# A change to a kernel

A Trainium2 kernel in raw Bass. Each change is traced through the code before it is run; then its result is given, and at the end why.

## The inputs

From the reference program:

~~~python
kernel_name = 'mk_cond_seq_d2_seqx_r4_4821d2'
~~~

The reference program's inputs, by name, type and shape:

~~~text
x: float32 [8, 512, 256]
cond_256: float32 [8, 64]
L0_cond_norm_w: float32 [256, 64]
L0_cond_up_w: float32 [2048, 256]
L0_cond_down_w: float32 [256, 1024]
L1_cond_attn_gamma_w: float32 [256, 64]
L1_cond_attn_beta_w: float32 [256, 64]
L1_cond_W_q: float32 [256, 256]
L1_cond_W_k: float32 [256, 256]
L1_cond_W_v: float32 [256, 256]
L1_cond_W_o: float32 [256, 256]
L1_cond_attn_alpha_w: float32 [256, 64]
L1_cond_ffn_gamma_w: float32 [256, 64]
L1_cond_ffn_beta_w: float32 [256, 64]
L1_cond_gate_w: float32 [1024, 256]
L1_cond_hidden_w: float32 [1024, 256]
L1_cond_out_w: float32 [256, 1024]
L1_cond_out_b: float32 [256]
L1_cond_ffn_alpha_w: float32 [256, 64]
~~~

## The kernel

This version passes the check below. Parts that the changes do not touch are left out, as marked.

~~~python
import concourse.bass as bass
from concourse import mybir
from contextlib import ExitStack
def cond_seq_kernel(nc, x_tok, xT, condT, vec_wT, up_wT, down_wT, wqT, wkT, wvT, woT, gate_wT, hidden_wT,
                    out_wT, out_b, out):
    f32 = mybir.dt.float32
    f32r = mybir.dt.float32r
    bf16 = mybir.dt.bfloat16
    ALU = mybir.AluOpType
    ACT = mybir.ActivationFunctionType
    AX = mybir.AxisListType
    P = 128
    B = condT.shape[1]
    C = condT.shape[0]
    D = vec_wT.shape[2]
    KD = D // P
    S = xT.shape[0] * P // B
    T = S // P
# ... lines 19 to 21 left out
    HD = 16
    G = 4
    J = 4
    GP = G // 2
# ... lines 26 to 29 left out
    PARTS = ((0, 0), (0, 1), (1, 0))
    ROWS = 3 * HD
    SROWS = ROWS + 2
    ctx = ExitStack()
    with ctx:
        def sb(stack, name, shape, dt=f32, side="left"):
            return stack.enter_context(nc.sbuf_tensor(name, shape, dt, side=side))
        def sem(name):
            return ctx.enter_context(nc.semaphore(name))
# ... lines 39 to 46 left out
        par = sb(ctx, "par", [P, B, 5 * KD])
        SCALE0, AGAM, ABET, FGAM, FBET = (KD * n for n in range(5))
# ... lines 49 to 57 left out
        wo = [sb(ctx, f"wo{i}", [P, GP, D], f32r) for i in range(2)]
        x_in = sb(ctx, "x_in", [P, T, KD, P])
# ... lines 60 to 96 left out
        par_ready = sem("par_ready")
# ... lines 98 to 147 left out
        pair_full = [sem("bank_a_full"), sem("bank_b_full")]
        pair_free = [sem("bank_a_free"), sem("bank_b_free")]
        q_in_high = sem("q_in_high")
        q_in_low = sem("q_in_low")
        f_in_high = sem("f_in_high")
        f_in_low = sem("f_in_low")
# ... lines 154 to 163 left out
        pv_done = sem("pv_done")
        o_read = sem("o_read")
        norm_steps = sem("norm_steps")
        on_done = sem("on_done")
        on_high = sem("on_high")
        on_low = sem("on_low")
        x2_done = [sem(f"x2_done{m}") for m in range(2)]
        square3_done = sem("square3_done")
        ms3_done = sem("ms3_done")
        rstd3_done = sem("rstd3_done")
        xn3_done = sem("xn3_done")
        x2_biased = sem("x2_biased")
        tanh_done = sem("tanh_done")
        prod_high = sem("prod_high")
        prod_low = sem("prod_low")
        y_done = sem("y_done")
        y_stored = [sem(f"y_stored{m}") for m in range(2)]
# ... lines 181 to 184 left out
        CREDIT2 = {pair_free[0]: 1, pair_free[1]: 1, raw_read: 1, exp_done: 1, pv_done: 2, o_read: 1, on_low: 1,
                   shift_loaded: 1, prod_low: 1, q_in_low: 1, f_in_low: 2,
                   x2_done[0]: 1, x2_done[1]: 1, y_done: 2, y_stored[0]: 1, y_stored[1]: 1}
        def credited(s, value):
            return value + CREDIT1.get(s, CREDIT2.get(s, 0))
# ... lines 190 to 235 left out
        def act_tile(act, n):
# ... lines 237 to 252 left out
            if live(n, 0):
                b = n // T
                act.wait_ge(par_ready, 1)
                act.wait_ge(xk_loaded[n % 2], (n // 2 + 1) * 16)
                act.wait_ge(x_split, credited(x_split, n))
                for k in range(KD):
                    last = nc.scalar.activation(xs[:, k, :], xk[:, n % 2, k, :], ACT.Copy,
                                                scale=par[:, b, SCALE0 + k:SCALE0 + k + 1])
                last.then_inc(x_scaled, 1)
# ... lines 262 to 265 left out
            if live(n, STORE):
                m = n - STORE
                b = m // T
                act.wait_ge(par_ready, 2)
# ... lines 270 to 272 left out
                for k in range(KD):
                    last = nc.scalar.activation(xa[:, m % 2, k, :], xn_bank[:, k * P:(k + 1) * P], ACT.Identity,
                                                scale=par[:, b, AGAM + k:AGAM + k + 1],
                                                bias=par[:, b, ABET + k:ABET + k + 1])
                last.then_inc(xa_done, 1)
# ... lines 278 to 301 left out
        def pe_tile(pe, n):
            def up(j, part, bank, col, free, full):
# ... lines 304 to 308 left out
                for i, (a, w, k) in enumerate(steps):
                    last = nc.tensor.matmul(bank[j][:], xs_part[a][:, m % 2, k, :],
                                            up_w[w][:, k, col + j * W:col + (j + 1) * W],
                                            start=(i == 0), stop=(i == len(steps) - 1))
                last.then_inc(full, 1)
# ... lines 314 to 323 left out
            if live(n, DOWN):
# ... lines 325 to 329 left out
                for k in range(KF):
                    last = nc.tensor.matmul(down_bank[:, 0:D], qT[:, m % 2, k, :], down_q[:, k, :],
                                            start=(k == 0), stop=(k == KF - 1))
                last.then_inc(down_done, 1)
            if live(n, STORE):
# ... lines 335 to 337 left out
                for k in range(KD):
                    last = nc.tensor.transpose(xn_bank[:, k * P:(k + 1) * P], xn[:, k * P:(k + 1) * P], ident[:])
                last.then_inc(xn_transposed, 1)
# ... lines 341 to 343 left out
        def dve_tile(dve, n):
            if live(n, 0):
# ... lines 346 to 351 left out
                nc.vector.tensor_scalar(ms[:], ss[:], 1.0 / D, EPS, ALU.mult, ALU.add).then_inc(ms_done, 1)
# ... lines 353 to 366 left out
            if live(n, DOWN):
# ... lines 368 to 374 left out
                nc.vector.scalar_tensor_tensor(x1t[:, m % T, :], down_bank[:, 0:D], dequant[:, m % 2:m % 2 + 1],
                                               xt[:, m % (T + 1), :], ALU.mult, ALU.add).then_inc(x1_done, 1)
            if live(n, NORM):
# ... lines 378 to 380 left out
                nc.vector.tensor_scalar(ms2[:], ss2[:], 1.0 / D, EPS, ALU.mult, ALU.add).then_inc(ms2_done, 1)
            if live(n, UP):
# ... lines 383 to 393 left out
                nc.vector.tensor_scalar(amax[:, 2:3], amax[:, 1:2], QMAX, None, ALU.mult).then_inc(scale_steps, 1)
# ... lines 395 to 397 left out
            if live(n, NORM):
# ... lines 399 to 401 left out
                nc.vector.tensor_scalar(xn[:], x1t[:, m % T, :], rstd2[:], None, ALU.mult).then_inc(xn_done, 1)
# ... lines 403 to 418 left out
        def load_late_sp(sp, numbers):
            for n in numbers:
# ... lines 421 to 425 left out
                for j in range(J):
                    for e in range(2):
                        row = 32 * j + HD * e
                        sp.dma_start(o_st[row:row + HD, :, :], wo_rows[e, j]).then_inc(weight_loaded[n], 16)
# ... lines 430 to 434 left out
        def up_high_act(act, i):
            act.wait_ge(up_loaded[i], 16)
            nc.scalar.activation(up_w[0][:, :, CHUNKS[i]], up_st[:, :, CHUNKS[i]], ACT.Copy).then_inc(up_high, 1)
# ... lines 438 to 441 left out
        def late_high_act(act, i):
# ... lines 443 to 445 left out
            nc.scalar.activation(piece(dst[0], part), piece(src, part), ACT.Copy).then_inc(high_done, 1)
        def late_low_pool(pool, i):
            n, part = PIECES[i]
            src, dst, _ = late[n]
            pool.wait_ge(high_done, i + 1)
# ... lines 451 to 461 stand in the diff
            pool.wait_ge(q_in_high, 1)
            last = nc.gpsimd.tensor_tensor(xa_part[1][:, k, :].rearrange("p (t n) -> p t n", t=T), x_in[:, :, k, :],
                                           xa_part[0][:, k, :].rearrange("p (t n) -> p t n", t=T).bitcast(f32),
                                           ALU.subtract)
            if k == KD - 1:
                last.then_inc(q_in_low, 1)
        def split_xa_pool(pool, c):
            pool.wait_ge(q_in_high, c + 1)
            nc.gpsimd.tensor_tensor(xa_part[1][:].rearrange("p k (t n) -> p t k n", t=T), x_in[:],
                                    xa_part[0][:].rearrange("p k (t n) -> p t k n", t=T).bitcast(f32),
                                    ALU.subtract).then_inc(q_in_low, 1)
# ... lines 473 to 484 left out
        def scale_pe(pe):
            pe.wait_ge(scale_loaded, 16 * 2)
            for k in range(KD):
                last = vector_pe(0, k)
            last.then_inc(vectors_done, 1)
        def vectors_pe(pe):
            pe.wait_ge(small_loaded, 16 * 2)
            pe.wait_ge(par_ready, 1)
            for v in range(1, 5):
                for k in range(KD):
                    last = vector_pe(v, k)
            last.then_inc(vectors_done, 1)
            for v in range(2):
                last = nc.tensor.matmul(psum[6][0:B, v * D:(v + 1) * D], cond_sb[:], vec_w[:, 5 + v, :],
                                        start=True, stop=True)
            last.then_inc(vectors_done, 1)
# ... lines 501 to 506 left out
        def scale_dve(dve):
            dve.wait_ge(vectors_done, 1)
            nc.vector.tensor_scalar(par[:, :, 0:KD], vectors_view()[:, :, 0:KD], 1.0, None, ALU.add) \
                .then_inc(par_ready, 1)
        def vectors_dve(dve):
            dve.wait_ge(vectors_done, 2)
            nc.vector.tensor_copy(par[:, :, KD:], vectors_view()[:, :, KD:]).then_inc(par_ready, 1)
            dve.wait_ge(par_ready, 2)
# ... lines 515 to 531 left out
        def down_mean_dve(dve):
# ... lines 533 to 536 left out
            nc.vector.tensor_scalar(wdeq[:], mean[:], 1.0 / QMAX, None, ALU.mult).then_inc(wdeq_ready, 1)
# ... lines 538 to 560 left out
        def before_sp(sp, n):
# ... lines 562 to 578 left out
            elif n == XA_NEXT_AT:
                for s in range(2):
                    sp.wait_ge(xa_stored[s], credited(xa_stored[s], 4 * 16))
                sp.wait_ge(q_in_low, credited(q_in_low, 1))
                load_xa_sp(sp, 1)
            elif 0 <= n - STACK_AT < 4:
                sp.wait_ge(stack_ones, 2)
                for w, half, r in STACK_SP[2 * (n - STACK_AT):2 * (n - STACK_AT) + 2]:
                    sp.wait_ge(pair_free[w], credited(pair_free[w], 1))
# ... lines 588 to 605 left out
        def before_pool(pool, n):
# ... lines 607 to 613 left out
            for half in range(2):
                if n == ONES_AT[half]:
                    nc.gpsimd.memset(k_stack[:, G * half:G * (half + 1), :].bitcast(f32), 1.0).then_inc(stack_ones, 1)
        def before_pe(pe, n):
# ... lines 618 to 621 left out
            for w in range(2):
                if n == QK_AT[w]:
                    pe.wait_ge(par_ready, 2)
# ... lines 625 to 629 left out
        def before_dve(dve, n):
# ... lines 631 to 635 left out
            elif n == STORE:
                vectors_dve(dve)
                alphas_dve(dve)
            for w in range(2):
                if n == QK_AT[w] + 1:
                    qk_dve(dve, 0, w, 0, psum[6 + w])
# ... lines 642 to 648 left out
        v_ext = sb(ctx, "v_ext", [P, T, G * J, HD + 1])
# ... lines 650 to 653 left out
        x1_in = sb(ctx, "x1_in", [P, T, D])
        xf_part = [sb(ctx, f"xf_part{i}", [P, KD, S], f32r) for i in range(2)]
        x2 = sb(ctx, "x2", [P, T, D])
        o_sb = sb(ctx, "o_sb", [P, S])
        o_tok = sb(ctx, "o_tok", [P, S])
        o_pair = sb(ctx, "o_pair", [P, S])
        inv_sum = sb(ctx, "inv_sum", [P, S // 32, 1])
        ss3 = sb(ctx, "ss3", [P, T])
        ms3 = sb(ctx, "ms3", [P, T])
        rstd3 = sb(ctx, "rstd3", [P, T])
        scratch = [sb(ctx, f"scratch{i}", [P, W]) for i in range(2)]
        score_bank = psum[0:3]
        ab = psum[3:5]
        o_bank = psum[5]
        SOFTMAX_SCALE = HD ** -0.5
        HALF = T // 2
        RAWS = 2 * T
        AHEAD = RAWS + 3
        HALVES = 2 * G * T
# ... lines 673 to 679 left out
        PROJECTION = [(a, m, k) for k in range(KD) for a, m in PARTS]
        def qk_pe(pe, c, m, w, use, bank=None):
            bank = ab[w] if bank is None else bank
            pe.wait_ge(q_in_low, credited(q_in_low, c + 1))
            pe.wait_ge(pair_free[w], credited(pair_free[w], use))
            weight = (wq, wk)[w]
            for i, (a, wp, k) in enumerate(PROJECTION):
                last = nc.tensor.matmul(bank[:], weight[wp][:, k, m * P:(m + 1) * P], xa_part[a][:, k, :],
                                        start=(i == 0), stop=(i == 5))
            last.then_inc(pair_full[w], 1)
        def qk_act(act, m, w, use, bank=None):
            bank = ab[w] if bank is None else bank
            act.wait_ge(pair_full[w], use + 1)
            nc.scalar.activation(staging(m, w)[0], bank[:], ACT.Copy, scale=SOFTMAX_SCALE if w == 0 else 1.0) \
                .then_inc(qk_high, 1)
        def qk_dve(dve, m, w, n, bank=None):
            bank = ab[w] if bank is None else bank
            dve.wait_ge(qk_high, n + w + 1)
            high, low = staging(m, w)
            nc.vector.scalar_tensor_tensor(low, bank[:], SOFTMAX_SCALE if w == 0 else 1.0, high.bitcast(f32),
                                           ALU.mult, ALU.subtract).then_inc(pair_free[w], 1)
        def stack_dma(eng, m, w, half, r):
            part = ((0, 0, 1), (0, 1, 0))[w][r]
# ... lines 703 to 714 stand in the diff
            act.wait_ge(pair_free[1], credited(pair_free[1], use + 1))
            if scores is not None:
                act.wait_ge(score_full, scores)
            for r in range(ROWS // HD - 2, ROWS // HD):
                stack_dma(act, m, 1, half, r)
        def v_pe(pe, c, m, use):
            pe.wait_ge(q_in_low, credited(q_in_low, c + 1))
            pe.wait_ge(pair_free[m], credited(pair_free[m], use))
            for t in range(HALF):
                tok = (m * HALF + t) * P
                for i, (a, wp, k) in enumerate(PROJECTION):
# ... lines 726 to 736 stand in the diff
        def raw_pe(pe, b, g, e, half):
            slot, qt = 2 * g + e // T, e % T
            if half == 1:
                if e == 0 and g % 2 == 0:
                    pe.wait_ge(stacked[g // 2], (b + 1) * STACK)
                pe.wait_ge(raw_read, credited(raw_read, b * (RAWS * G) + (RAWS * g + e)))
            rows = slice(64 * half, 64 * half + ROWS)
            mm = nc.tensor.matmul(raw_pair[:, half, :], q_stack[rows, slot, qt * P:(qt + 1) * P],
                                  k_stack[rows, slot, :], start=True, stop=True)
            if half == 0:
                mm.then_inc(raw_full, 1)
        def maximum_dve(dve, b, g, e):
            dve.wait_ge(raw_full, b * (RAWS * G) + (RAWS * g + e + 1))
            nc.vector.reduce_max(rowmax[:, e:e + RAWS + 1:RAWS], raw_pair[:], AX.X).then_inc(raw_read, 1)
        def shift_dve(dve, b, g):
            n = J * T
            dve.wait_ge(raw_read, credited(raw_read, b * (RAWS * G) + RAWS * (g + 1)))
            nc.vector.tensor_scalar(shift[:, 0:n], rowmax[:], -1.0, None, ALU.mult).then_inc(shift_high, 1)
            dve.wait_ge(shift_high, b * G + (g + 1))
            nc.vector.scalar_tensor_tensor(shift[:, n:2 * n], rowmax[:], -1.0, shift[:, 0:n].bitcast(f32), ALU.mult,
                                           ALU.subtract).then_inc(shift_low, 1)
            dve.wait_ge(shift_low, b * G + (g + 1))
            dve.wait_ge(shift_loaded, credited(shift_loaded, (b * G + g) * SHIFTS))
            nc.vector.transpose(shift_rows[:], shift[:].bitcast(f32)).then_inc(shift_turned, 1)
        def shift_sp(sp, b, g):
            sp.wait_ge(shift_turned, b * G + (g + 1))
# ... lines 763 to 769 left out
        def score_pe(pe, b, g, kt, j):
# ... lines 771 to 773 left out
            if kt == 0 and j == 0:
                pe.wait_ge(shift_loaded, credited(shift_loaded, (b * G + (g + 1)) * SHIFTS))
            rows = slice(64 * half, 64 * half + SROWS)
            nc.tensor.matmul(score_bank[c % 3][:], k_stack[rows, slot, kt * P:(kt + 1) * P], q_stack[rows, slot, :],
                             start=True, stop=True).then_inc(score_full, 1)
        def exp_act(act, b, g, kt, j):
            if j == 0:
                act.wait_ge(pv_done, credited(pv_done, b * 16 + (4 * g + kt - 1)))
# ... lines 782 to 784 left out
        def values_pe(pe, b, g, kt, v_use=None):
            if v_use is not None:
                m = kt // HALF
                pe.wait_ge(pair_free[m], credited(pair_free[m], v_use[m] + 1))
            pe.wait_ge(exp_done, credited(exp_done, b * 64 + (16 * g + J * (kt + 1))))
            if kt == 0:
                pe.wait_ge(o_read, credited(o_read, b * G + g))
            for j in range(J):
                last = nc.tensor.matmul(o_bank[32 * j:32 * j + HD + 1, :], v_ext[:, kt, J * g + j, :],
                                        probs[:, (kt % 2) * J + j, :], start=(kt == 0), stop=(kt == T - 1))
            last.then_inc(pv_done, 1)
        def normalise_dve(dve, b, g):
            sums_dve(dve, b, g)
            divide_dve(dve, b, g)
            turn_dve(dve, b, g // 2)
        def sums_dve(dve, b, g):
            dve.wait_ge(pv_done, credited(pv_done, b * 16 + 4 * (g + 1)))
            nc.vector.transpose(o_tok[:], o_bank[:]).then_inc(o_read, 1)
        def divide_dve(dve, b, g):
            blocks = o_tok[:].rearrange("p (q d) -> p q d", d=32)
            dve.wait_ge(o_read, credited(o_read, b * G + (g + 1)))
            nc.vector.reciprocal(inv_sum[:], blocks[:, :, HD:HD + 1]).then_inc(norm_steps, 1)
            dve.wait_ge(norm_steps, b * (2 * G) + (2 * g + 1))
            pairs = o_pair[:].rearrange("p (q e d) -> p q e d", e=2, d=HD)
            nc.vector.tensor_tensor(pairs[:, :, g % 2, :], blocks[:, :, 0:HD],
                                    inv_sum[:].broadcast_to([P, S // 32, HD]), ALU.mult).then_inc(norm_steps, 1)
        def turn_dve(dve, b, gp):
            dve.wait_ge(norm_steps, b * (2 * G) + (4 * gp + 4))
            dve.wait_ge(on_low, credited(on_low, b * GP + gp))
            nc.vector.transpose(o_sb[:], o_pair[:]).then_inc(on_done, 1)
        def normalise_act(act, b, gp, wo_use=None):
            act.wait_ge(on_done, b * GP + (gp + 1))
            if wo_use is not None:
                act.wait_ge(pair_free[1], credited(pair_free[1], wo_use + 1))
            nc.scalar.activation(split[:, gp, :], o_sb[:], ACT.Copy).then_inc(on_high, 1)
# ... lines 820 to 823 left out
        def bank_view(m):
            return ab[m][:].rearrange("p (t n) -> p t n", t=HALF)
        def halves(tile, m):
            return tile[:, m * HALF:(m + 1) * HALF, :]
        def by_tiles(tile):
            return tile[:].rearrange("p (t n) -> p t n", t=HALF)
        def wo_pe(pe, c, t, use):
# ... lines 831 to 833 left out
            if t % HALF == 0:
                pe.wait_ge(pair_free[m], credited(pair_free[m], use))
            steps = [(a, wp, gp) for gp in range(GP) for a, wp in PARTS]
            for i, (a, wp, gp) in enumerate(steps):
                last = nc.tensor.matmul(ab[m][:, (t % HALF) * D:(t % HALF + 1) * D],
                                        split[:, 4 * a + gp, t * P:(t + 1) * P], wo[wp][:, gp, :],
                                        start=(i == 0), stop=(i == len(steps) - 1))
            if t % HALF == HALF - 1:
                last.then_inc(pair_full[m], 1)
        def wo_dve(dve, c, m, use):
            dve.wait_ge(aalpha_loaded, (c + 1) * 16)
            dve.wait_ge(pair_full[m], use + 1)
            dve.wait_ge(y_done, credited(y_done, 2 * c - 1 + m))
            nc.vector.tensor_tensor(by_tiles(scratch[m]), bank_view(m),
                                    aalpha[:].unsqueeze(1).broadcast_to([P, HALF, D]), ALU.mult) \
                .then_inc(pair_free[m], 1)
        def x2_dve(dve, c, m, use, rows=None):
            dve.wait_ge(x1_loaded, (c + 1) * 16)
            if rows is None:
                dve.wait_ge(y_stored[m], credited(y_stored[m], c * 16))
            dve.wait_ge(pair_free[m], credited(pair_free[m], use + 1))
            nc.vector.tensor_tensor(halves(rows or x2, m), halves(x1_in, m), by_tiles(scratch[m]), ALU.add) \
                .then_inc(x2_done[m], 1)
        def squares_act(act, c, m, rows=None):
            act.wait_ge(x2_done[m], credited(x2_done[m], c + 1))
            for t in range(m * HALF, (m + 1) * HALF):
                last = nc.scalar.activation(scratch[m][:, (t % HALF) * D:(t % HALF + 1) * D], (rows or x2)[:, t, :],
                                            ACT.Square,
                                            accum_out=ss3[:, t:t + 1])
            last.then_inc(square3_done, 1)
        def mean_dve(dve, c):
            dve.wait_ge(square3_done, 2 * c + 2)
            nc.vector.tensor_scalar(ms3[:], ss3[:], 1.0 / D, EPS, ALU.mult, ALU.add).then_inc(ms3_done, 1)
        def rstd_pool(pool, c):
            pool.wait_ge(ms3_done, c + 1)
            nc.gpsimd.tensor_tensor(rstd3[:], ms3[:], minus_half[:], ALU.pow).then_inc(rstd3_done, 1)
        def normed_rows(t):
            return x1_in[:, t, :]
        def last_normed_rows(t):
# ... lines 873 to 921 stand in the diff
        def gate_act(act, c, f, use, spare=False):
            act.wait_ge(pair_full[0], use + (f + 1))
            if f > 0:
                act.wait_ge(pair_free[1], credited(pair_free[1], use + f))
            nc.scalar.activation(scratch[0][:], work_bank(0, f, spare)[:], ACT.Tanh, scale=0.5).then_inc(tanh_done, 1)
        def gate_dve(dve, c, f, spare=False):
            dve.wait_ge(tanh_done, c * NH + (f + 1))
            nc.vector.scalar_tensor_tensor(scratch[0][:], scratch[0][:], 1.0, work_bank(0, f, spare)[:], ALU.add, ALU.mult) \
                .then_inc(pair_free[0], 1)
        def product_dve(dve, c, f, use, spare=False):
            dve.wait_ge(pair_free[0], credited(pair_free[0], use + (f + 1)))
            dve.wait_ge(prod_low, credited(prod_low, c * NH + f))
            dve.wait_ge(pair_full[1], use + (f + 1))
            nc.vector.scalar_tensor_tensor(scratch[1][:], scratch[0][:], 0.5, work_bank(1, f, spare)[:], ALU.mult, ALU.mult) \
                .then_inc(pair_free[1], 1)
        def product_act(act, c, f, use, staged):
            if f == RESERVED:
                act.wait_ge(stacked[1], staged * STACK)
            act.wait_ge(pair_free[1], credited(pair_free[1], use + (f + 1)))
            nc.scalar.activation(hid[0][:, f, :], scratch[1][:], ACT.Copy).then_inc(prod_high, 1)
# ... lines 942 to 945 left out
        def out_pe(pe, c, t, half, use):
            m = t // HALF
            if half == 0 and t % HALF == 0:
                pe.wait_ge(pair_free[m], credited(pair_free[m], use))
            pe.wait_ge(prod_low, credited(prod_low, c * NH + NH // 2 * (half + 1)))
            steps = [(a, wp, f) for f in range(NH) for a, wp in PARTS]
            n = len(steps) // 2
            for i in range(half * n, half * n + n):
                a, wp, f = steps[i]
                last = nc.tensor.matmul(ab[m][:, (t % HALF) * D:(t % HALF + 1) * D], hid[a][:, f, t * P:(t + 1) * P],
                                        out_w[wp][:, f, :], start=(i == 0), stop=(i == len(steps) - 1))
            if t % HALF == HALF - 1 and half == 1:
                last.then_inc(pair_full[m], 1)
        def out_dve(dve, c, m, use):
            dve.wait_ge(fscale_loaded, (c + 1) * 16)
            dve.wait_ge(prod_low, credited(prod_low, c * NH + NH))
            dve.wait_ge(pair_full[m], use + 1)
            nc.vector.tensor_tensor(by_tiles(scratch[m]), bank_view(m),
                                    fscale[:].unsqueeze(1).broadcast_to([P, HALF, D]), ALU.mult).then_inc(pair_free[m], 1)
        def out_pool(pool, c, m, use):
# ... lines 966 to 984 stand in the diff
                table[XF_AT] = [("xf",)]
                for f in range(NH):
                    table[FFN_AT + 2 * f] = [("gate", f)]
                    table[FFN_AT + 2 * f + 1] = [("hidden", f)]
                for n, pieces in enumerate(OUT_PIECES if following else OUT_PIECES[:LAST_PIECES]):
# ... lines 990 to 1007 stand in the diff
            if h == FILL_NEXT:
                pe.wait_ge(pair_free[0], credited(pair_free[0], u + at["qk0"][0] + 1))
            for i in range(FILL):
                nc.tensor.matmul(ab[0][:], wo[0][:, i % GP, 0:P], wo[1][:, 0:2, :].rearrange("p g n -> p (g n)"),
                                 start=(i == 0), stop=(i == FILL - 1))
        BEFORE = 1
        USES_FIRST, USES_LOOP = uses(False, 2)[1], uses(True, 2)[1]
        def last_of(b, g):
            return (b, g - 1) if g > 0 else (b - 1, G - 1)
        def excursion_pe(pe, b, h, following):
            g, kt = h // 2 // T, h // 2 % T
            rb, rg, e = raw_at(b, h + AHEAD)
            raws = following or h + AHEAD < RAWS * G
# ... lines 1021 to 1024 left out
        def pe_batch(pe, b, u, ffn, following):
            table, at = plan(ffn, following), uses(ffn, following)[0]
            for h in range(HALVES):
                excursion_pe(pe, b, h, following)
                n = h // 2
                if h % 2 == 0 and (n > 0 or ffn):
                    pb, pg = last_of(b, n // T) if n % T == 0 else (b, n // T)
                    values_pe(pe, pb, pg, (n - 1) % T, both(u, at["v"]) if n in (1, 1 + HALF) else None)
                if not ffn and not table[h] and h % 2 == 1:
                    fill_pe(pe, h, u, at)
                for p in table[h]:
                    if p[0] == "qk":
                        qk_pe(pe, b if p[1] == 1 else b + 1, p[1], p[2], u + at[f"qk{p[1]}"][p[2]])
                    elif p[0] == "v":
                        v_pe(pe, b, p[1], u + at["v"][p[1]])
                    elif p[0] == "wo":
                        wo_pe(pe, b - 1, p[1], u + at["wo"][p[1] // HALF])
                    elif p[0] == "xf":
                        xf_pe(pe, b - 1, both(u, at["xf"]))
                    elif p[0] == "out":
                        out_pe(pe, b - 1, p[1], p[2], u + at["out"])
                    else:
                        hidden_pe(pe, b - 1, 0 if p[0] == "gate" else 1, p[1], u + at["hidden"])
        def act_batch(act, b, u, ffn, following):
            table, at = plan(ffn, following), uses(ffn, following)[0]
            for h in range(HALVES):
                g, kt = h // 2 // T, h // 2 % T
                done = table[h - 1] if h > 0 else []
                for p in done:
                    if p[0] == "gate":
                        gate_act(act, b - 1, p[1], u + at["hidden"])
                    elif p[0] == "qk" and p[1:] != (1, 0):
                        qk_act(act, p[1], p[2], u + at[f"qk{p[1]}"][p[2]])
                for x in range(2):
                    exp_act(act, b, g, kt, 2 * (h % 2) + x)
                for p in done:
                    if p[0] == "hidden":
                        product_act(act, b - 1, p[1], u + at["hidden"], b + 1)
                if h == 0:
# ... lines 1064 to 1080 stand in the diff
            table, at = plan(ffn, following), uses(ffn, following)[0]
            for h in range(HALVES + 1):
# ... lines 1083 to 1104 stand in the diff
                    if e == RAWS - 1:
# ... lines 1106 to 1118 stand in the diff
                    divide_dve(dve, *last_of(b, g))
                if h == 0:
                    qk_dve(dve, 1, 0, 4 * b + 2)
                if h == 0 and ffn:
                    turn_dve(dve, b - 1, GP - 1)
# ... lines 1124 to 1127 left out
        def pool_batch(pool, b, u, ffn, following):
            table, at = plan(ffn, following), uses(ffn, following)[0]
            for h in range(HALVES + 1):
                g = h // 2 // T
                done = table[h - 1] if h > 0 else []
                if ffn and h == 1:
# ... lines 1134 to 1145 stand in the diff
                        product_pool(pool, b - 1, p[1])
                    elif p[0] == "out" and p[1] % HALF == HALF - 1 and p[2] == 1:
                        out_pool(pool, b - 1, p[1] // HALF, u + at["out"])
        def sp_x1(sp, c):
            sp.dma_start(x1_in[:], x1_dram[c].rearrange("t p n -> p t n")).then_inc(x1_loaded, 16)
# ... lines 1151 to 1155 left out
            sp.dma_start(fscale[:], alpha_dram[c, D:2 * D].partition_broadcast(P)).then_inc(fscale_loaded, 16)
        def sp_store(sp, c):
            for m in range(2):
                sp.wait_ge(y_done, credited(y_done, 2 * c + (m + 1)))
                sp.dma_start(out[c, m * HALF * P:(m + 1) * HALF * P, :].rearrange("(t p) n -> p t n", p=P),
# ... lines 1161 to 1167 stand in the diff
            sp_x1(sp, b)
            if following > 1:
                sp.wait_ge(q_in_low, credited(q_in_low, b + 2))
                load_xa_sp(sp, b + 2)
            if ffn:
# ... lines 1173 to 1175 left out
            if following:
                stack_sp(sp, 0, both(u, at["qk0"]), b * 64 + 32)
            if ffn:
                sp_fscale(sp, b - 1)
            shift_sp(sp, b, 3)
            if following:
                shift_sp(sp, b + 1, 0)
            if ffn:
                sp_store(sp, b - 1)
        END = BEFORE + USES_FIRST + (B - 2) * USES_LOOP + uses(True, 0)[1]
        LAST_OUT = BEFORE + USES_FIRST + (B - 2) * USES_LOOP + uses(True, 0)[0]["out"]
        LAST_BANKS = (psum[2], psum[5], psum[6], psum[7])
# ... lines 1188 to 1195 left out
        def sp_after(sp):
            sp_fscale(sp, B - 1)
            for t in range(T):
                sp.wait_ge(out_added, t + 1)
                sp.dma_start(out[B - 1, t * P:(t + 1) * P, :], x1_in[:, t, :]).then_inc(out_stored, 16)
            for m in range(2):
                sp.wait_ge(y_stored[m], credited(y_stored[m], (B - 1) * 16))
            sp.wait_ge(out_stored, T * 16)
        def act_before(act):
            phase1_program(act, act_tile, before_act)
        def act_after(act):
# ... lines 1207 to 1213 stand in the diff
        def pool_before(pool):
            phase1_program(pool, pool_tile, before_pool)
            pool.wait_ge(x1_done, credited(x1_done, B * T))
            nc.gpsimd.memset(v_ext[:, :, :, HD:HD + 1], 1.0).then_inc(ones_ready, 1)
        def pool_after(pool):
# ... lines 1219 to 1225 stand in the diff
        def pe_before(pe):
            phase1_program(pe, pe_tile, before_pe)
            pe.wait_ge(gelu_done, credited(gelu_done, 2 * B * T))
            pe.wait_ge(h_done, credited(h_done, 2 * B * T))
            pe.wait_ge(xa_done, credited(xa_done, B * T))
            pe.wait_ge(x1_done, credited(x1_done, B * T))
        def fill_last(pe, count):
            for i in range(count):
                nc.tensor.matmul(psum[2][:], wo[0][:, i % GP, 0:P], wo[1][:].rearrange("p g n -> p (g n)"),
                                 start=(i == 0), stop=(i == count - 1))
        def last_out_pe(pe, t, half):
            pe.wait_ge(prod_low, credited(prod_low, (B - 1) * NH + NH // 2 * (half + 1)))
            steps = [(a, wp, f) for f in range(NH) for a, wp in PARTS]
            n = len(steps) // 2
            for i in range(half * n, half * n + n):
                a, wp, f = steps[i]
                last = nc.tensor.matmul(LAST_BANKS[t][:, 0:D], hid[a][:, f, t * P:(t + 1) * P], out_w[wp][:, f, :],
                                        start=(i == 0), stop=(i == len(steps) - 1))
            if half == 1:
                last.then_inc(out_full, 1)
        def pe_after(pe):
            values_pe(pe, B - 1, G - 1, T - 1)
            for pieces in OUT_PIECES[LAST_PIECES:]:
                for t, half in pieces:
                    out_pe(pe, B - 2, t, half, LAST_OUT)
            for t in range(T):
                wo_pe(pe, B - 1, t, END)
            fill_last(pe, 10)
            xf_pe(pe, B - 1, (END + 1, END + 1), last_normed_rows)
            fill_last(pe, 12)
            for f in range(NH):
                for n in range(2):
                    hidden_pe(pe, B - 1, n, f, END + 2, True)
# ... lines 1259 to 1265 left out
        def last_out_dve(dve, t):
# ... lines 1267 to 1269 left out
            nc.vector.tensor_tensor(scaled, LAST_BANKS[t][:, 0:D], fscale[:], ALU.mult).then_inc(out_scaled, 1)
            dve.wait_ge(x2_biased, B)
            dve.wait_ge(out_scaled, t + 1)
            nc.vector.tensor_tensor(x1_in[:, t, :], x1_in[:, t, :], scaled, ALU.add).then_inc(out_added, 1)
        def dve_after(dve):
            normalise_dve(dve, B - 1, G - 1)
            out_dve(dve, B - 2, 1, LAST_OUT)
            for m in range(2):
                wo_dve(dve, B - 1, m, END)
                x2_dve(dve, B - 1, m, END, x1_in)
            mean_dve(dve, B - 1)
            normed_dve(dve, B - 1, x1_in, last_normed_rows)
            xf_dve(dve, B - 1, (END + 1, END + 1), B)
            for f in range(NH):
                gate_dve(dve, B - 1, f, True)
                product_dve(dve, B - 1, f, END + 2, True)
            for t in range(T):
                last_out_dve(dve, t)
# ... lines 1288 to 1342 left out
~~~

## The check

Each version is built for the chip and then run in the instruction-level simulator with its race detector on. The run must end, and the outputs must be finite and agree with the reference within bounds. A version can fail by a data race, a semaphore race, a deadlock, NaN or inf, wrong values, a read of memory that it has not written, or a refusal by the build. The simulator fills memory that was never written with NaN and refuses most reads of bytes that still belong to an earlier tile.

## Change 1, to the kernel above

~~~diff
--- before.py
+++ after.py
@@ -451,11 +451,8 @@
             nc.gpsimd.tensor_tensor(piece(dst[1], part), piece(src, part), piece(dst[0], part).bitcast(f32), ALU.subtract)
         def load_xa_sp(sp, c):
             sp.dma_start(x_in[:], xa_dram[c].rearrange("t p k n -> p t k n")).then_inc(xa_loaded, 16)
-        def split_xa_act(act, c, v_use=None):
+        def split_xa_act(act, c):
             act.wait_ge(xa_loaded, (c + 1) * 16)
-            if v_use is not None:
-                for m in range(2):
-                    act.wait_ge(pair_free[m], credited(pair_free[m], v_use[m] + 1))
             nc.scalar.activation(xa_part[0][:].rearrange("p k (t n) -> p t k n", t=T), x_in[:], ACT.Copy) \
                 .then_inc(q_in_high, 1)
         def split_first_pool(pool, k):
@@ -703,12 +700,12 @@
             eng.dma_start((q_stack, k_stack)[w][64 * half + r:64 * half + ROWS:ROWS // HD, G * m:G * m + G, :]
                           .bitcast(f32), staging(m, w)[part][64 * half:64 * half + 64, :].bitcast(f32)) \
                 .then_inc(stacked[m], 16)
-        def stack_sp(sp, m, uses, scores=None):
-            for w, rows in ((0, range(ROWS // HD)), (1, range(ROWS // HD - 2))):
+        def stack_sp(sp, m, uses, scores=None, all_rows=False):
+            for w in range(2):
                 sp.wait_ge(pair_free[w], credited(pair_free[w], uses[w] + 1))
                 if scores is not None:
                     sp.wait_ge(score_full, scores)
-                for r in rows:
+                for r in range(ROWS // HD - (2 if w == 1 and not all_rows else 0)):
                     for half in range(2):
                         stack_dma(sp, m, w, half, r)
         def stack_act(act, m, half, use, scores=None):
@@ -726,11 +723,11 @@
                     last = nc.tensor.matmul(ab[m][:, t * D:(t + 1) * D], xa_part[a][:, k, tok:tok + P],
                                             wv[wp][:, k, :], start=(i == 0), stop=(i == 5))
             last.then_inc(pair_full[m], 1)
-        def v_dve(dve, c, m, use):
-            dve.wait_ge(pv_done, credited(pv_done, c * 16))
-            dve.wait_ge(pair_full[m], use + 1)
-            nc.vector.tensor_scalar(v_ext[:, m * HALF:(m + 1) * HALF, :, 0:HD],
-                                    ab[m][:].rearrange("p (t h d) -> p t h d", t=HALF, d=HD), 1.0, None, ALU.mult) \
+        def v_act(act, c, m, use):
+            act.wait_ge(pv_done, credited(pv_done, c * 16))
+            act.wait_ge(pair_full[m], use + 1)
+            nc.scalar.activation(v_ext[:, m * HALF:(m + 1) * HALF, :, 0:HD],
+                                 ab[m][:].rearrange("p (t h d) -> p t h d", t=HALF, d=HD), ACT.Copy) \
                 .then_inc(pair_free[m], 1)
         def raw_at(b, n):
             return b + n // (RAWS * G), n % (RAWS * G) // RAWS, n % RAWS
@@ -873,49 +870,64 @@
             return x_in[:, t, :, :].rearrange("p k n -> p (k n)")
         def normed_dve(dve, c, rows=None, normed=None):
             dve.wait_ge(rstd3_done, c + 1)
-            for t in range(T):
+            for t in range(HALF):
                 last = nc.vector.tensor_scalar((normed or normed_rows)(t), (rows or x2)[:, t, :], rstd3[:, t:t + 1], None, ALU.mult)
+            last.then_inc(xn3_done, 1)
+        def normed_act(act, c, rows=None, normed=None):
+            act.wait_ge(rstd3_done, c + 1)
+            for t in range(HALF, T):
+                last = nc.scalar.activation((normed or normed_rows)(t), (rows or x2)[:, t, :], ACT.Copy,
+                                            scale=rstd3[:, t:t + 1])
             last.then_inc(xn3_done, 1)
         def bias_pool(pool, c, rows=None):
             pool.wait_ge(fbias_loaded, (c + 1) * 16)
-            pool.wait_ge(xn3_done, c + 1)
+            pool.wait_ge(xn3_done, 2 * c + 2)
             rows = rows or x2
             nc.gpsimd.tensor_tensor(rows[:], rows[:], fbias[:].unsqueeze(1).broadcast_to([P, T, D]), ALU.add) \
                 .then_inc(x2_biased, 1)
         def xf_pe(pe, c, use, normed=None):
-            pe.wait_ge(xn3_done, c + 1)
-            for k in reversed(range(KD)):
+            pe.wait_ge(xn3_done, 2 * c + 2)
+            for k in range(KD):
                 pe.wait_ge(pair_free[k], credited(pair_free[k], use[k]))
                 for t in range(T):
                     last = nc.tensor.transpose(ab[k][:, t * P:(t + 1) * P], (normed or normed_rows)(t)[:, k * P:(k + 1) * P],
                                                ident[:])
                 last.then_inc(pair_full[k], 1)
+        def affine(c, k):
+            return par[:, c, FGAM + k:FGAM + k + 1], par[:, c, FBET + k:FBET + k + 1]
         def xf_dve(dve, c, use, splits):
+            gamma, beta = affine(c, 0)
             dve.wait_ge(q_in_low, credited(q_in_low, splits))
+            dve.wait_ge(pair_full[0], use[0] + 1)
+            nc.vector.tensor_scalar(x_in[:, :, 0, :], ab[0][:].rearrange("p (t n) -> p t n", t=T), gamma, beta,
+                                    ALU.mult, ALU.add).then_inc(pair_free[0], 1)
+        def xf_act(act, c, use, splits):
             for k in range(KD):
-                dve.wait_ge(pair_full[k], use[k] + 1)
-            for k in reversed(range(KD)):
-                nc.vector.tensor_scalar(x_in[:, :, k, :], ab[k][:].rearrange("p (t n) -> p t n", t=T),
-                                        par[:, c, FGAM + k:FGAM + k + 1], par[:, c, FBET + k:FBET + k + 1],
-                                        ALU.mult, ALU.add).then_inc(pair_free[k], 1)
-        def xf_act(act, c, use):
-            for k in reversed(range(KD)):
-                act.wait_ge(pair_free[k], credited(pair_free[k], use[k] + 1))
-                nc.scalar.activation(xf_part[0][:, k, :].rearrange("p (t n) -> p t n", t=T), x_in[:, :, k, :],
-                                     ACT.Copy).then_inc(f_in_high, 1)
-        def xf_pool(pool, c):
-            for n, k in enumerate(reversed(range(KD))):
-                pool.wait_ge(f_in_high, KD * c + (n + 1))
+                gamma, beta = affine(c, k)
+                act.wait_ge(pair_full[k], use[k] + 1)
+                act.wait_ge(par_ready, 2)
+                nc.scalar.activation(xf_part[0][:, k, :], ab[k][:], ACT.Identity, bias=beta, scale=gamma) \
+                    .then_inc(f_in_high, 1)
+            act.wait_ge(q_in_low, credited(q_in_low, splits))
+            act.wait_ge(par_ready, 2)
+            nc.scalar.activation(x_in[:, :, 1, :], ab[1][:].rearrange("p (t n) -> p t n", t=T), ACT.Identity,
+                                 bias=beta, scale=gamma).then_inc(pair_free[1], 1)
+        def xf_pool(pool, c, use):
+            for k in range(KD):
+                pool.wait_ge(f_in_high, KD * c + (k + 1))
+                pool.wait_ge(pair_free[k], credited(pair_free[k], use[k] + 1))
                 nc.gpsimd.tensor_tensor(xf_part[1][:, k, :].rearrange("p (t n) -> p t n", t=T), x_in[:, :, k, :],
                                         xf_part[0][:, k, :].rearrange("p (t n) -> p t n", t=T).bitcast(f32),
                                         ALU.subtract).then_inc(f_in_low, 1)
         def work_bank(n, f, spare):
             return psum[n] if spare and f % 2 == 1 else ab[n]
         def hidden_pe(pe, c, n, f, use, spare=False):
-            pe.wait_ge(f_in_low, credited(f_in_low, KD * (c + 1)))
+            pe.wait_ge(f_in_high, KD * (c + 1))
             pe.wait_ge(pair_free[n], credited(pair_free[n], use + (max(f - 1, 0) if spare else f)))
             weight = (gate_w, hidden_w)[n]
-            for i, (a, wp, k) in enumerate(PROJECTION):
+            for i, (a, wp, k) in enumerate([(a, wp, k) for a, wp in PARTS for k in range(KD)]):
+                if n == 0 and f == 0 and a == 1:
+                    pe.wait_ge(f_in_low, credited(f_in_low, KD * c + (k + 1)))
                 last = nc.tensor.matmul(work_bank(n, f, spare)[:], weight[wp][:, k, f * P:(f + 1) * P], xf_part[a][:, k, :],
                                         start=(i == 0), stop=(i == 5))
             last.then_inc(pair_full[n], 1)
@@ -966,19 +978,17 @@
             pool.wait_ge(x2_biased, c + 1)
             pool.wait_ge(pair_free[m], credited(pair_free[m], use + 1))
             nc.gpsimd.tensor_tensor(halves(x2, m), halves(x2, m), by_tiles(scratch[m]), ALU.add).then_inc(y_done, 1)
-        V_AT, WO_AT, XF_AT, FFN_AT, OUT_AT = (1, 4), 2, 7, 10, 26
-        Q_AT, K_AT, TO_STACK = 8, 9, 16
-        SPLIT_XA_AT = V_AT[1] + 1
-        OUT_PIECES = ([(0, 0)], [(2, 0)], [(0, 1)], [(1, 0), (1, 1)], [(2, 1)], [(3, 0), (3, 1)])
-        LAST_PIECES = 4
+        WO_AT, XF_AT, FFN_AT, OUT_AT = 2, 6, 8, 24
+        QK0_AT, TO_STACK = (4, 5), 16
+        OUT_PIECES = ([(0, 0)], [(2, 0)], [(0, 1)], [(1, 0)], [(1, 1)], [(2, 1)], [(3, 0)], [(3, 1)])
+        LAST_PIECES = 5
         def plan(ffn, following):
             table = [[] for _ in range(HALVES)]
             table[0] = [("qk", 1, 0), ("qk", 1, 1)]
-            for m in range(2):
-                table[V_AT[m]] = [("v", m)]
+            table[1] = [("v", 0), ("v", 1)]
             if following:
-                table[Q_AT] = [("qk", 0, 0)]
-                table[K_AT] = [("qk", 0, 1)]
+                for w in range(2):
+                    table[QK0_AT[w]] = [("qk", 0, w)]
             if ffn:
                 table[WO_AT] = [("wo", 0), ("wo", 1)]
                 table[WO_AT + 1] = [("wo", 2), ("wo", 3)]
@@ -990,18 +1000,16 @@
                     table[OUT_AT + n] = [("out", t, half) for t, half in pieces]
             return table
         def uses(ffn, following):
-            qk0 = ["qk0"] if following else []
-            orders = [["qk1", "v"] + ["wo"] * ffn + ["xf"] * ffn + qk0,
-                      ["qk1"] + ["wo"] * ffn + ["v"] + ["xf"] * ffn + qk0]
-            at = {stage: tuple(order.index(stage) for order in orders) for stage in orders[0]}
-            n = len(orders[0])
+            order = ["qk1", "v"] + ["wo"] * ffn + ["qk0"] * (following > 0) + ["xf"] * ffn
+            at = {stage: (n, n) for n, stage in enumerate(order)}
+            n = len(order)
             at["hidden"] = n
             at["out"] = n + NH
             return at, (n + NH + 1 if ffn else n)
         def both(u, stage):
             return tuple(u + n for n in stage)
         FILL = 3
-        FILL_FIRST, FILL_NEXT = WO_AT + 1, K_AT + 2
+        FILL_FIRST, FILL_NEXT = 3, QK0_AT[1] + 2
         def fill_pe(pe, h, u, at):
             if h == FILL_FIRST:
                 pe.wait_ge(pair_free[0], credited(pair_free[0], u + at["v"][0] + 1))
@@ -1064,17 +1072,19 @@
                     qk_act(act, 1, 0, u + at["qk1"][0])
                 if ffn and h == 1:
                     normalise_act(act, b - 1, GP - 1)
-                if h in (2, 3):
-                    stack_act(act, 1, h - 2, u + at["qk1"][1])
+                if h in (1, 2):
+                    v_act(act, b, h - 1, u + at["v"][h - 1])
+                if following and h == 2:
+                    split_xa_act(act, b + 1)
                 if g == 2 and h % 8 == 2:
                     normalise_act(act, b, 0, u + at["wo"][1] if ffn else None)
                 for m in range(2):
                     if ffn and h == WO_AT + 1 + m:
                         squares_act(act, b - 1, m)
-                if following and h == SPLIT_XA_AT:
-                    split_xa_act(act, b + 1, both(u, at["v"]))
-                if ffn and h == XF_AT + 1:
-                    xf_act(act, b - 1, both(u, at["xf"]))
+                if ffn and h == WO_AT + 2:
+                    normed_act(act, b - 1)
+                if ffn and h == XF_AT:
+                    xf_act(act, b - 1, both(u, at["xf"]), b + 2 if following else b + 1)
                 if following and h in (TO_STACK, TO_STACK + 1):
                     stack_act(act, 0, h - TO_STACK, u + at["qk0"][1], b * 64 + 32)
         def dve_batch(dve, b, u, ffn, following):
@@ -1083,22 +1093,19 @@
                 g = h // 2 // T
                 done = table[h - 1] if h > 0 else []
                 for p in done:
-                    if p[0] == "v":
-                        v_dve(dve, b, p[1], u + at["v"][p[1]])
-                    elif p == ("qk", 1, 1):
-                        qk_dve(dve, 1, 1, 4 * b + 2)
+                    if p in (("qk", 1, 1), ("qk", 0, 1)):
+                        qk_dve(dve, p[1], 1, 4 * b + (2 if p[1] == 1 else 4))
                     elif p[0] == "wo" and p[1] % HALF == HALF - 1:
                         wo_dve(dve, b - 1, p[1] // HALF, u + at["wo"][p[1] // HALF])
                         if p[1] == T - 1:
                             x2_dve(dve, b - 1, 1, u + at["wo"][1])
-                    elif p[0] == "xf":
-                        xf_dve(dve, b - 1, both(u, at["xf"]), b + 2 if following else b + 1)
                     elif p[0] == "hidden":
                         product_dve(dve, b - 1, p[1], u + at["hidden"])
                     elif p[0] == "out" and p[1] % HALF == HALF - 1 and p[2] == 1:
                         out_dve(dve, b - 1, p[1] // HALF, u + at["out"])
                 if ffn and h == WO_AT + 3:
                     mean_dve(dve, b - 1)
+                    normed_dve(dve, b - 1)
                 if h < HALVES and (following or h + AHEAD < RAWS * G):
                     rb, rg, e = raw_at(b, h + AHEAD)
                     maximum_dve(dve, rb, rg, e)
@@ -1106,13 +1113,13 @@
                         shift_dve(dve, rb, rg)
                 if ffn and h == WO_AT + 1:
                     x2_dve(dve, b - 1, 0, u + at["wo"][0])
-                if ffn and h == WO_AT + 3:
-                    normed_dve(dve, b - 1)
+                if ffn and h == XF_AT:
+                    xf_dve(dve, b - 1, both(u, at["xf"]), b + 2 if following else b + 1)
                 for p in done:
                     if p[0] == "gate":
                         gate_dve(dve, b - 1, p[1])
-                    elif p[0] == "qk" and p[1] == 0:
-                        qk_dve(dve, 0, p[2], 4 * b + 4)
+                    elif p == ("qk", 0, 0):
+                        qk_dve(dve, 0, 0, 4 * b + 4)
                 if h < HALVES and h % 8 == 0 and (g > 0 or ffn):
                     sums_dve(dve, *last_of(b, g))
                 if h == 0 and ffn:
@@ -1134,12 +1141,12 @@
                     normalise_pool(pool, b - 1, GP - 1)
                 if g == 2 and h % 8 == 2:
                     normalise_pool(pool, b, 0)
+                if following and h == 2:
+                    split_xa_pool(pool, b + 1)
                 if ffn and h == WO_AT + 3:
                     rstd_pool(pool, b - 1)
-                if following and h == SPLIT_XA_AT:
-                    split_xa_pool(pool, b + 1)
-                if ffn and h == XF_AT + 1:
-                    xf_pool(pool, b - 1)
+                if ffn and h == XF_AT:
+                    xf_pool(pool, b - 1, both(u, at["xf"]))
                     bias_pool(pool, b - 1)
                 for p in done:
                     if p[0] == "hidden":
@@ -1161,7 +1168,7 @@
                              halves(x2, m)).then_inc(y_stored[m], 16)
         def sp_batch(sp, b, u, ffn, following):
             at = uses(ffn, following)[0]
-            stack_sp(sp, 1, both(u, at["qk1"]))
+            stack_sp(sp, 1, both(u, at["qk1"]), all_rows=True)
             shift_sp(sp, b, 1)
             if ffn:
                 sp.wait_ge(f_in_low, credited(f_in_low, b * KD))
@@ -1207,7 +1214,8 @@
             normalise_act(act, B - 1, GP - 1)
             for m in range(2):
                 squares_act(act, B - 1, m, x1_in)
-            xf_act(act, B - 1, (END + 1, END + 1))
+            normed_act(act, B - 1, x1_in, last_normed_rows)
+            xf_act(act, B - 1, (END + 1, END + 1), B)
             for f in range(NH):
                 gate_act(act, B - 1, f, END + 2, True)
                 product_act(act, B - 1, f, END + 2, B)
@@ -1219,7 +1227,7 @@
             normalise_pool(pool, B - 1, GP - 1)
             out_pool(pool, B - 2, 1, LAST_OUT)
             rstd_pool(pool, B - 1)
-            xf_pool(pool, B - 1)
+            xf_pool(pool, B - 1, (END + 1, END + 1))
             bias_pool(pool, B - 1, x1_in)
             for f in range(NH):
                 product_pool(pool, B - 1, f)
~~~

### Trace

1. Hunks in order.
 - `split_xa_act`: drops the `pair_free` waits.
 - `stack_sp`: `all_rows` option.
 - `v_dve` becomes `v_act`: `ab[m]` to `v_ext`.
 - `normed_dve` covers t 0-1, new `normed_act` t 2-3; `xn3_done` waits become 2c+2.
 - `xf_pe`, `xf_dve`, `xf_act`, `xf_pool`: ascending k, `ab[0]`/`ab[1]`, `x_in`, `xf_part`, `f_in_high`, `pair_free`. `hidden_pe`: new order and waits.
 - Constants, `plan`, `uses`, `FILL_*`.
 - `act_batch`, `dve_batch`, `pool_batch`, `sp_batch`, and the tails: call positions.

2. Does the dropped wait leave `xa_part[0]` unprotected? Its last readers before the rewrite are the qk1 matmuls (table[0]) and `v_pe` (table[1]). ACT at h=2 runs `v_act(act, b, 1, ...)` first, which waits `pair_full[1]` at u+2; h=1 waited on `pair_full[0]`. The skill's TensorE page says matmuls complete in program order, so all v reads are finished. The pool split waits `q_in_high`, c+1. Closed by v_act's `act.wait_ge(pair_full[m], use + 1)`.

3. Stacking count. Before: SP 6+2 DMAs and ACT 4, total 12. After: SP 3*2+3*2 = 12, and the `act_batch` call for m=1 is gone. For m=0 the split is still 8+4. `stacked[1]` rises by 192 either way. PE first needs it for g=2, raw index 16 = 5+11, at h=5. SP needs only the frees of qk1, so no cycle.

4. Bank uses, middle batch (ffn, following): qk1=0, v=1, wo=2, qk0=3, xf=4, hidden=5, for both banks. Tables: qk1 at 0, v at 1, wo at 2 and 3, qk0 at 4 and 5, xf at 6: the same order. Each stage frees each bank once: `qk_dve`, `v_act`, `wo_dve`, `qk_dve`, then xf by DVE (bank 0) and ACT (bank 1). First batch: qk1=0, v=1, qk0=2, total 3. Last: qk1, v, wo, xf, hidden=4. The tail keeps END, END+1, END+2. Fill at h=3 waits v's free and at h=7 qk0's; no fill lies between qk0 at 4-5 and 7.

5. `qk_high` values: ACT does (1,0) at h=0, (1,1) at 1, (0,0) at 5, (0,1) at 6. DVE waits 4b+3, 4b+4, 4b+5, 4b+6, in that order. `staging` is among the left-out lines, so aliasing between its m=0 tile and other buffers cannot be settled; `product_act` still guards the reserved `hid` slot with `stacked[1]`.

6. `v_act`: it waits `pv_done` b*16, reached by `values_pe` in PE's h=0. PE at h=2 needs `pair_free[0]` of v, done by ACT at h=1; at h=6 it needs `pair_free[1]`, done at ACT h=2. ACT reads PSUM and writes SBUF, which is legal. The ones column is untouched.

7. Can `normed_act` at ACT h=4 deadlock? It needs `rstd3_done`, from `ms3_done`, from DVE h=5, which needs `square3_done` 2c+2. Squares for m=1 precede it in the same ACT iteration. DVE reaches h=5 after `maximum_dve` at h=4, which needs PE's excursion at h=4. ACT has already issued exps through h=4. With three score banks, PE up to one half-step ahead needs no later exp; the exact excursion lines are left out. `shift_dve(b,1)` at h=4 needs only group 0's shift load. The printed lines show no cycle.

8. `xn3_done` has two incrementers. A value 2c+2 needs both of batch c, unless one runs ahead; batch c+1 needs `rstd_pool(c+1)`, behind `bias_pool(c)`, which waited 2c+2. No ambiguity. `normed_act` overwrites `x1_in` halves that `x2_dve` read; x2_done, square3, ms3 and rstd3 chain that. Bias modifies x2 only after both readers.

9. xf at h=6. PE needs `pair_free[1]` of qk0, from DVE's done loop at h=6, which needs ACT's `qk_act` before the exps of h=6. ACT then waits `pair_full[k]`. Pool waits `f_in_high` 2c+1 and `pair_free[0]`, then 2c+2 and `pair_free[1]`. DVE writes `x_in` k=0 and ACT k=1, each after `q_in_low` for the split, so `x_in` is free. SP reloads it only after `f_in_low` b*KD and `q_in_low`. Closed.

10. ACT also reads `ab[0]` yet only DVE frees it. Can gate overwrite it early? `hidden_pe` waits `f_in_high`, KD*(c+1), which counts both ACT reads. Bank 1 is freed by ACT's second read, behind the first. Closed.

11. ACT and DVE may read `ab[0]` together after `pair_full[0]`. No line orders the two reads. The skill's PSUM page counts simultaneous reads of one bank and quadrant as a collision on hardware. Both are reads, so no data dependence is broken; whether the simulator's detector reports a read pair is not shown. This stays open as the largest risk.

12. `hidden_pe` order: (0,0) k0,k1; (0,1) k0,k1; (1,0) k0,k1. The low part is waited at i=4 and 5 with `f_in_low` KD*c+1 and +2 for gate f=0; later matmuls follow on PE. Start at i=0, stop at i=5: the same products. Values: DVE and ACT may round k=0 differently, but low is `x_in` minus high, so the sum still gives x_in.

13. Reuse of `xf_part[0]` by ACT in the next batch: `product_act` of the last f waited on `pair_free[1]`, behind `pair_full[1]` of hidden. `par` is covered by `par_ready`, 2. `rstd3` is rewritten only after `xn3_done` was met in Pool.

14. Out pieces: eight at 24-31; gate/hidden run from 8 to 23 with NH=8. Groups in one bank: (0,0),(0,1),(1,0),(1,1), never two open together. In the last batch five pieces end with (1,1) at h=28; `out_dve` for m=0 runs at 29; the remaining three run in `pe_after`, and DVE/Pool do m=1 there.

15. Tail: `last_normed_rows` puts normed rows in `x_in`. The k=0 transposes read `x_in[:, t, 0, :]`; DVE overwrites only k=0 after `pair_full[0]`, ACT only k=1 after `pair_full[1]`. Pool's previous reads of `x_in` precede gate's `pair_full` through `f_in_low`. `bias_pool` on `x1_in` waits 2B. Closed.

16. Weighing: counts, reuse and order close on the printed lines. The riskiest new access is ACT's read of `ab[0]` beside DVE's. Its reuse is closed by `pe.wait_ge(f_in_high, KD * (c + 1))`, while the read pair itself could only fail as a bank conflict. The forecast is a pass, with B as the alternative.

Verdict before the run: it passes the check (chance of passing: 66 in 100).

### Result

The version failed with a data race.

~~~text
PsumBankConflict: PSUM bank conflict (core 0): Activation READ(bank3) and the earlier DVE READ(bank3) both use PSUM bank 3, partitions 0-31, and nothing orders them: the earlier instruction is DVE instruction #564 and engine Activation is only synchronized with DVE instructions through #561.
Prior Instruction I-9200 : DVE TensorScalarPtr out=[dt.float32@x_in_set:[[1024, 128], [256, 4], [1, 128]]] in=[dt.float32@bank3_set:[[512, 128], [1, 512]], dt.float32@par_set:R[DVE_tmp_9207][[80, 128], [1, 1]], dt.float32@par_set:R[DVE_tmp_9213][[80, 128], [1, 1]]] op0=AluOpType.mult reverse0=False op1=AluOpType.add reverse1=False apply_transpose=False is_tensor_scalar_addr=False is_scalar_tensor_tensor=False is_tensor_tensor_scan=False negate_second_output=False  update:S[bank_a_free]++1
Current Instruction I-1930 : ACT Activation out=[dt.float32r@xf_part0_set:[[1024, 128], [1, 512]]] in=[dt.float32@bank3_set:[[512, 128], [1, 512]], dt.float32@par_set:R[Activation_tmp_1922][[80, 128], [1, 1]], dt.float32@par_set:R[Activation_tmp_1928][[80, 128], [1, 1]], 0] func=ActivationFunctionType.Identity  update:S[f_in_high]++1
~~~

## Trying a fix

Step 11 found it. `bank3` is `ab[0]`: the DVE `TensorScalarPtr` #564 is the read in `xf_dve`, the `Activation` is the k=0 read in `xf_act`, and ACT is synchronized only through #561. The repair makes ACT wait for `bank_a_free`, which #564 increments.

~~~diff
--- before.py
+++ after.py
@@ -903,4 +903,5 @@
                                     ALU.mult, ALU.add).then_inc(pair_free[0], 1)
         def xf_act(act, c, use, splits):
+            act.wait_ge(pair_free[0], credited(pair_free[0], use[0] + 1))
             for k in range(KD):
                 gamma, beta = affine(c, k)
~~~

The DVE read of `ab[0]` now completes before ACT reads it, in the loop and in the tail. `hidden_pe` still waits for `f_in_high`, so PE cannot overwrite the bank in between. DVE needs only PE's `pair_full[0]` and the split there, nothing from ACT's `xf_act`, so no cycle is expected. Bank 1 has ACT as its only xf reader. A fault in left-out lines, hidden behind this one, is the remaining risk. Chance of passing: 86 in 100.

The patched version failed with a data race.

~~~text
RaceCondition: Single-core race (core 0)
WRITE(o_tok) without proper synchronization with prior op READ(o_tok) which is DVE instruction #1136, but this WRITE is only synchronized with DVE instructions through #1135.
Prior Instruction I-9871 : DVE TensorTensor wait:S[norm_steps]>=61 out=[dt.float32@o_pair_set:[[512, 128], [32, 16], [1, 16]]] in=[dt.float32@o_tok_set:[[512, 128], [32, 16], [1, 16]], dt.float32@inv_sum_set:[[16, 128], [1, 16], [0, 16]]] op=AluOpType.mult  update:S[norm_steps]++1
Current Instruction I-9877 : DVE StreamTranspose wait:S[pv_done]>=130 out=[dt.float32@o_tok_set:[[512, 128], [1, 512]]] in=[dt.float32@bank5_set:[[512, 128], [1, 512]]]  update:S[o_read]++1
~~~

### A second try, on top of the first

The bank conflict is gone; this fault, which it hid, now shows. 61 is the wait inside `divide_dve` for the product of b=7, g=2, called at h=24; 130 is the wait of `sums_dve` for b=7, g=3, called from `dve_after`. That transpose overwrites `o_tok`, which #1136 may still read, and `pv_done` does not order it. Before the change, FFN_AT=10 left `gate_dve` and `product_dve` pairs after h=24, and `out_dve`'s wait on `prod_low`, behind the last `product_dve`, proved #1136 complete. FFN_AT=8 ends them before that divide. At h=29, `out_dve` waits only on earlier work. #1136 raises `norm_steps` to 62, which is 2*(7*4+3). The repair waits for this count in `sums_dve`, which covers every caller and keeps the new schedule. `turn_dve` already waits on `norm_steps`.

~~~diff
--- before.py
+++ after.py
@@ -796,4 +796,5 @@
             turn_dve(dve, b, g // 2)
         def sums_dve(dve, b, g):
+            dve.wait_ge(norm_steps, b * (2 * G) + 2 * g)
             dve.wait_ge(pv_done, credited(pv_done, b * 16 + 4 * (g + 1)))
             nc.vector.transpose(o_tok[:], o_bank[:]).then_inc(o_read, 1)
~~~

Before group g of batch b, exactly 2*(b*G+g) increments of `norm_steps` have been issued, all by earlier DVE instructions, so the wait is always met and cannot deadlock; for the first group it is zero. It orders the old reads of `o_tok` and `inv_sum` before the new writes. The `bank3` repair stays. The remaining risk is another tail order that the old FFN placement supplied, such as one on `o_pair` or `scratch`. Chance of passing: 84 in 100.

The patched version passed the check.

The pass confirms both waits together; the patched version was not run on a chip. They cure the two faults and give up the overlap of ACT's k=0 read with DVE's, which must not happen. Try 2's "called at h=24" is a slip: the call comes at h=25, in left-out lines; the only printed `divide_dve` call in `dve_batch` is under `if h == 0 and ffn:`. "`product_dve` pairs after h=24" is false: one pair remains, at h=25 and h=26.

## Why change 1 failed

Two engines that access one PSUM bank and quadrant at the same time collide, reads against reads included. That is the Trainium skill's PSUM page, which measured ScalarE-read with VectorE-read raising `PSUM_COLLISION`, mostly with wrong data; the check reports such a pair when nothing orders the two. A wait of both engines on `pair_full[0]` orders each read after PE, not one against the other. A chip would be harmed whenever the reads overlap (not run). Earlier, only DVE read the bank in this stage, and `xf_act` read `x_in` after `pair_free[k]`.

The second rule is the checker's: a later DVE write needs a wait or an explicit drain that proves the earlier DVE read complete; program order alone does not satisfy it. Neither the messages nor a run show that a chip would meet this second fault. The old schedule likely supplied that proof through the last `product_dve`, whose place relative to the `divide_dve` call rests on left-out lines. The added wait on `norm_steps` no longer depends on what runs in between.

The trace in hindsight. Step 11 correctly said that no line orders the two reads, and that the page counts such reads as a collision on hardware, but then gave it little weight because "no data dependence is broken". The check's fault list does not mention bank conflicts, so the checker's view was indeed open. The harm on a chip was not: the PSUM page that the step cited reports wrong data for colliding reads.

Step 16 then ranked an established, unordered collision as a mere alternative to a pass. Its closing line, `pe.wait_ge(f_in_high, KD * (c + 1))`, protects reuse of the bank by PE and says nothing about DVE against ACT. Step 10 asked the same reuse question and is sound as far as it goes.

The second fault was not named. Step 14 placed gate and hidden at 8 to 23 but did not ask which DVE buffers had relied on the later position. `o_tok`, rewritten by `sums_dve`, was one. The counts in steps 3, 4 and 5 are not contradicted by the messages.

To carry over. When a change gives a PSUM bank a second reading engine, look for a wait that orders the two reads against each other; a shared wait on the producer's semaphore does not, and reads of one bank and quadrant by two engines collide when they overlap. When a change moves work earlier, recheck each buffer whose reuse was ordered only by waits inside the moved work.
